# A change to a kernel

A Trainium2 kernel in Tile for eight cores. Each change is traced through the code before it is run; then its result is given, and at the end why.

## The inputs

From the reference program:

~~~python
kernel_name = 'mk_seq_postln_d1_jaxref_r4_5de41b'
~~~

The reference program's inputs, by name, type and shape, before any split over the cores:

~~~text
L0_attn_embedded: bfloat16 [8, 512, 256]
L0_attn_Wq: bfloat16 [256, 256]
L0_attn_bq: bfloat16 [256]
L0_attn_Wk: bfloat16 [256, 256]
L0_attn_bk: bfloat16 [256]
L0_attn_Wv: bfloat16 [256, 256]
L0_attn_bv: bfloat16 [256]
L0_attn_gamma: bfloat16 [256]
L0_attn_beta: bfloat16 [256]
L0_ffn_w1_w: bfloat16 [1024, 256]
L0_ffn_w1_s: bfloat16 [1024]
L0_ffn_w2_w: bfloat16 [1024, 256]
L0_ffn_w2_s: bfloat16 [1024]
L0_ffn_h1_w: bfloat16 [1024, 1024]
L0_ffn_h1_s: bfloat16 [1024]
L0_ffn_h2_w: bfloat16 [1024, 1024]
L0_ffn_h2_s: bfloat16 [1024]
L0_ffn_w3_w: bfloat16 [256, 1024]
L0_ffn_w3_s: bfloat16 [256]
~~~

## The kernel

This version passes the check below.

~~~python
import concourse.bass as bass
from concourse import mybir
from concourse.masks import make_identity
BF = mybir.dt.bfloat16
F32 = mybir.dt.float32
ACT = mybir.ActivationFunctionType
ALU = mybir.AluOpType
AX = mybir.AxisListType
def input_shard_spec():
    return {"L0_attn_embedded": (("core_a", "core_b", "hbm"), None, None)}
def kernel(tc, ins, outs):
    nc = tc.nc
    out = outs[0]
    x_d = ins["L0_attn_embedded"][0]
    SC = 1.0 / float(512.0 ** 0.5)
    EPS = 1e-5
    from contextlib import ExitStack
    with ExitStack() as es:
        cp = es.enter_context(tc.sbuf_pool(name="consts", bufs=1))
        wp = es.enter_context(tc.sbuf_pool(name="weights", bufs=1))
        ap_ = es.enter_context(tc.sbuf_pool(name="acts", bufs=1))
        pp = es.enter_context(tc.sbuf_pool(name="probs", bufs=3))
        tp = es.enter_context(tc.sbuf_pool(name="tmp", bufs=2))
        ps_s = es.enter_context(tc.psum_pool(name="ps_s", bufs=3))
        ps_t = es.enter_context(tc.psum_pool(name="ps_t", bufs=3))
        ps_a = es.enter_context(tc.psum_pool(name="ps_a", bufs=1))
        ps_m = es.enter_context(tc.psum_pool(name="ps_m", bufs=1))
        ET = mybir.EngineType
        es.enter_context(tc.manual_schedule(engines={ET.PE, ET.Activation, ET.DVE, ET.Pool, ET.SP}))
        wqP = wp.tile([128, 2, 16, 32], BF, name="wqP")
        wkP = wp.tile([128, 2, 16, 32], BF, name="wkP")
        nc.gpsimd.memset(wqP[:], 0.0)
        nc.vector.memset(wkP[:], 0.0)
        def wload(name, d, rows, cols):
            t = wp.tile([128, cols // 128, rows], BF, name=name)
            nc.sync.dma_start_transpose(out=t[:], in_=d)
            return t
        xT = wload("xT", x_d, 512, 256)
        wqT = wload("wqT", ins["L0_attn_Wq"][:, :], 256, 256)
        wkT = wload("wkT", ins["L0_attn_Wk"][:, :], 256, 256)
        wvT = wload("wvT", ins["L0_attn_Wv"][:, :], 256, 256)
        w1T = wload("w1T", ins["L0_ffn_w1_w"][:, :], 1024, 256)
        w2T = wload("w2T", ins["L0_ffn_w2_w"][:, :], 1024, 256)
        h1T = wload("h1T", ins["L0_ffn_h1_w"][:, :], 1024, 1024)
        h2T = wload("h2T", ins["L0_ffn_h2_w"][:, :], 1024, 1024)
        w3T = wload("w3T", ins["L0_ffn_w3_w"][:, :], 256, 1024)
        brow = cp.tile([1, 2, 16, 32], BF, name="brow")
        nc.vector.memset(brow[:], 0.0)
        nc.vector.memset(brow[:, 1, :, 16:17], 1.0)
        nc.scalar.dma_start(out=brow[:, 0, :, 0:16], in_=ins["L0_attn_bq"][:].rearrange("(o h d) -> o h d", o=1, d=16))
        nc.scalar.dma_start(out=brow[:, 1, :, 0:16], in_=ins["L0_attn_bk"][:].rearrange("(o h d) -> o h d", o=1, d=16))
        bvr = cp.tile([1, 256], BF, name="bvr")
        nc.scalar.dma_start(out=bvr[:], in_=ins["L0_attn_bv"][:].rearrange("(o c) -> o c", o=1))
        or1 = cp.tile([1, 128], BF, name="or1")
        nc.vector.memset(or1[:], 1.0)
        x_sb = ap_.tile([128, 4, 256], BF, name="x_sb")
        nc.gpsimd.dma_start(out=x_sb[:], in_=x_d.rearrange("(t p) c -> p t c", p=128))
        scr = cp.tile([16, 128], BF, name="scr")
        s1r = cp.tile([128, 1024], BF, name="s1r")
        s2r = cp.tile([128, 1024], BF, name="s2r")
        nc.gpsimd.dma_start(out=s1r[:], in_=ins["L0_ffn_w1_s"][:].partition_broadcast(128))
        nc.gpsimd.dma_start(out=s2r[:], in_=ins["L0_ffn_w2_s"][:].partition_broadcast(128))
        for i, n in enumerate(["h1_s", "h2_s"]):
            nc.gpsimd.dma_start(out=scr[8 * i:8 * i + 8, :], in_=ins["L0_ffn_" + n][:].rearrange("(a b) -> a b", b=128))
        gam = cp.tile([128, 256], BF, name="gam")
        bet = cp.tile([128, 256], BF, name="bet")
        w3s = cp.tile([128, 256], BF, name="w3s")
        nc.gpsimd.dma_start(out=gam[:], in_=ins["L0_attn_gamma"][:].partition_broadcast(128))
        nc.gpsimd.dma_start(out=bet[:], in_=ins["L0_attn_beta"][:].partition_broadcast(128))
        nc.gpsimd.dma_start(out=w3s[:], in_=ins["L0_ffn_w3_s"][:].partition_broadcast(128))
        ident = cp.tile([128, 128], BF, name="ident")
        make_identity(nc, ident[:])
        one1 = cp.tile([1, 1], BF, name="one1")
        nc.vector.memset(one1[:], 1.0)
        mps = [cp.tile([128, 4, 32], BF, name="mpad%d" % i) for i in range(3)]
        for m_ in mps:
            nc.vector.memset(m_[:], 0.0)
        vone = cp.tile([128, 32], BF, name="vone")
        nc.vector.memset(vone[:], 0.0)
        nc.vector.memset(vone[:, 16:17], 1.0)
        mhalf = cp.tile([128, 1], F32, name="mhalf")
        nc.vector.memset(mhalf[:], -0.5)
        def padw(P_, T_, eng):
            o, i = P_[:, :, :, 0:16], T_[:].rearrange("p a (h d) -> p a h d", d=16)
            if eng is nc.scalar:
                eng.copy(o, i)
            else:
                eng.tensor_copy(o, i)
        bps = ps_m.tile([128, 8], F32, name="mm")
        for j in range(2):
            for g in range(4):
                nc.tensor.matmul(bps[:, 4 * j + g:4 * j + g + 1],
                                 brow[:, j, 4 * g:4 * g + 4, :].rearrange("p h d -> p (h d)"), one1[:],
                                 start=True, stop=True)
        bcol = cp.tile([128, 8], F32, name="bcol")
        nc.vector.tensor_copy(bcol[:], bps[:])
        scol = cp.tile([128, 16], F32, name="scol")
        def mk_scol():
            sps = ps_m.tile([128, 16], BF, name="mm")
            nc.tensor.transpose(sps[:], scr[:], ident[0:16, 0:16])
            nc.vector.tensor_copy(scol[:], sps[:])
        qT = ap_.tile([128, 4, 512], BF, name="qT")
        kT = ap_.tile([128, 4, 512], BF, name="kT")
        qA = ap_.tile([128, 4, 512], BF, name="qA")
        vF = ap_.tile([128, 4, 16, 32], BF, name="vF")
        vZ = ap_.tile([128, 4, 16, 32], BF, name="vZ")
        nc.gpsimd.memset(vF[:], 0.0)
        nc.gpsimd.memset(vF[:, :, :, 16:17], 1.0)
        nc.gpsimd.memset(vZ[:], 0.0)
        def proj_qk(dst, wP, j, g, pool, nm, eng):
            p = pool.tile([128, 512], F32, name=nm)
            for a in range(2):
                nc.tensor.matmul(p[:], wP[:, a, 4 * g:4 * g + 4, :].rearrange("p h d -> p (h d)"), xT[:, a, :],
                                 start=(a == 0), stop=(a == 1))
            bias = bcol[:, 4 * j + g:4 * j + g + 1]
            if eng is nc.scalar:
                nc.scalar.activation(dst[:, g, :], p[:], ACT.Identity, bias=bias)
            else:
                nc.vector.tensor_scalar(out=dst[:, g, :], in0=p[:], scalar1=bias, scalar2=None, op0=ALU.add)
        def proj_v(kt):
            p = ps_t.tile([128, 256], F32, name="st")
            for a in range(2):
                nc.tensor.matmul(p[:], xT[:, a, kt * 128:(kt + 1) * 128], wvT[:, a, :], start=(a == 0), stop=False)
            nc.tensor.matmul(p[:], or1[:], bvr[:], start=False, stop=True)
            nc.scalar.copy(vF[:, kt, :, 0:16], p[:].rearrange("p (h d) -> p h d", d=16))
            nc.gpsimd.tensor_copy(vZ[:, kt, :, 0:16], vF[:, kt, :, 0:16])
        def s_head(u, hh):
            g, qt = divmod(u, 4)
            r = slice(32 * hh, 32 * hh + 32)
            s = ps_s.tile([128, 512], F32, name="s")
            nc.tensor.matmul(s[:], qT[r, g, qt * 128:(qt + 1) * 128], kT[r, g, :], start=True, stop=True)
            nc.vector.tensor_reduce(out=mps[u % 3][:, hh, 16:17], in_=s[:], axis=AX.X, op=ALU.max, negate=True)
        def q_part(u):
            g, qt = divmod(u, 4)
            c = slice(qt * 128, qt * 128 + 128)
            p = ps_m.tile([128, 128], F32, name="mm")
            nc.tensor.matmul(p[:], mps[u % 3][:].rearrange("p h d -> p (h d)"), ident[:], start=True, stop=False)
            nc.tensor.matmul(p[:], ident[:], qT[:, g, c], start=False, stop=True)
            nc.scalar.copy(qA[:, g, c], p[:])
        avs = [None] * 4
        Ps = {}
        def t_head(u, hh):
            g, qt = divmod(u, 4)
            c = slice(qt * 128, qt * 128 + 128)
            if hh == 0:
                Ps[u] = pp.tile([128, 4, 4, 128], BF, name="P")
            r = slice(32 * hh, 32 * hh + 32)
            st = ps_t.tile([128, 4, 128], F32, name="st")
            for kt in range(4):
                nc.tensor.matmul(st[:, kt, :], kT[r, g, kt * 128:(kt + 1) * 128], qA[r, g, c], start=True, stop=True)
            nc.scalar.activation(Ps[u][:, hh], st[:], ACT.Exp, scale=SC)
        Pms = {}
        def mask(u):
            g, qt = divmod(u, 4)
            Pms[u] = pp.tile([128, 4, 128], BF, name="Pm")
            nc.gpsimd.affine_select(out=Pms[u][:], in_=Ps[u][:, :, qt, :], pattern=[[0, 4], [-1, 128]],
                                    compare_op=ALU.is_ge, fill=0.0, base=0, channel_multiplier=1)
        def av_part(u):
            g, qt = divmod(u, 4)
            if qt == 0:
                avs[g] = ps_a.tile([128, 512], F32, name="av")
            av = avs[g]
            c = slice(qt * 128, qt * 128 + 128)
            P, Pm = Ps.pop(u), Pms.pop(u)
            mms = [(kt, "F" if kt > qt else "1", False) for kt in range(4)] + [(qt, "Z", True)]
            for n, (kt, w, masked) in enumerate(mms):
                for hh in range(4):
                    r = slice(32 * hh, 32 * hh + 32)
                    W = vone[:] if w == "1" else (vF if w == "F" else vZ)[:, kt, 4 * g + hh, :]
                    nc.tensor.matmul(av[r, c], W, Pm[:, hh, :] if masked else P[:, hh, kt, :],
                                     start=(n == 0), stop=(n == 4), skip_group_check=True)
        x1 = ap_.tile([128, 4, 256], BF, name="x1")
        x1T = ap_.tile([128, 2, 512], BF, name="x1T")
        xb = ap_.tile([128, 4, 256], F32, name="xb")
        def stats(src):
            st6 = tp.tile([128, 6], F32, name="st6")
            mv = tp.tile([128, 2], F32, name="mv")
            rs = tp.tile([128, 1], F32, name="rs")
            nc.vector.bn_stats(st6[:], src)
            nc.vector.bn_aggr(mv[:], st6[:])
            nc.vector.tensor_scalar(out=rs[:], in0=mv[:, 1:2], scalar1=EPS, scalar2=None, op0=ALU.add)
            nc.gpsimd.tensor_tensor(out=rs[:], in0=rs[:], in1=mhalf[:], op=ALU.pow)
            return mv, rs
        def z_steps(g):
            fast = g in (1, 3)
            T = {}
            def tr():
                T["zt"] = tp.tile([128, 16, 32], F32, name="zt")
                nc.vector.transpose(out=T["zt"][:], in_=avs[g][:].rearrange("p (t j) -> p j t", j=16))
            def rec():
                T["rd"] = tp.tile([128, 16, 1], F32, name="rd")
                nc.vector.reciprocal(T["rd"][:], T["zt"][:, :, 16:17])
            eng = nc.vector if fast else nc.gpsimd
            def mul():
                T["y"] = tp.tile([128, 16, 16], F32, name="y")
                eng.tensor_tensor(out=T["y"][:], in0=T["zt"][:, :, 0:16], in1=T["rd"][:].to_broadcast([128, 16, 16]), op=ALU.mult)
                T["yf"] = T["y"][:].rearrange("p j d -> p (j d)")
            def add():
                eng.tensor_tensor(out=T["yf"], in0=T["yf"], in1=x_sb[:, g, :], op=ALU.add)
            def mkstats(key, nm):
                def bn():
                    T["st6"] = tp.tile([128, 6], F32, name="st6")
                    nc.vector.bn_stats(T["st6"][:], T[key])
                def agg():
                    T["mv"] = tp.tile([128, 2], F32, name="mv")
                    nc.vector.bn_aggr(T["mv"][:], T["st6"][:])
                def rs():
                    T["rs"] = tp.tile([128, 1], F32, name="rs")
                    nc.vector.tensor_scalar(out=T["rs"][:], in0=T["mv"][:, 1:2], scalar1=EPS, scalar2=None, op0=ALU.add)
                    nc.gpsimd.tensor_tensor(out=T["rs"][:], in0=T["rs"][:], in1=mhalf[:], op=ALU.pow)
                def nmr():
                    T["nm"] = tp.tile([128, 1], F32, name="nm")
                    nc.vector.scalar_tensor_tensor(out=T["nm"][:], in0=T["mv"][:, 0:1], scalar=-1.0, in1=T["rs"][:],
                                                   op0=ALU.mult, op1=ALU.mult)
                return [bn, agg, rs] + ([nmr] if nm else [])
            def yn():
                T["yn"] = tp.tile([128, 256], F32, name="yn")
                T["ynf"] = T["yn"][:]
            def n1f():
                yn()
                nc.vector.scalar_tensor_tensor(out=T["ynf"], in0=T["yf"], scalar=T["mv"][:, 0:1], in1=gam[:],
                                               op0=ALU.subtract, op1=ALU.mult)
            def n2f():
                nc.vector.scalar_tensor_tensor(out=T["ynf"], in0=T["ynf"], scalar=T["rs"][:], in1=xb[:, g, :],
                                               op0=ALU.mult, op1=ALU.add)
            def n3f():
                nc.vector.tensor_scalar(out=x1[:, g, :], in0=T["ynf"], scalar1=T["mv"][:, 0:1], scalar2=T["rs"][:],
                                        op0=ALU.subtract, op1=ALU.mult)
            def n1s():
                yn()
                nc.scalar.activation(T["ynf"], T["yf"], ACT.Identity, bias=T["nm"][:], scale=T["rs"][:])
            def n2s():
                nc.gpsimd.tensor_tensor(out=T["ynf"], in0=T["ynf"], in1=gam[:], op=ALU.mult)
                nc.gpsimd.tensor_tensor(out=T["ynf"], in0=T["ynf"], in1=xb[:, g, :], op=ALU.add)
            def n3s():
                nc.scalar.activation(x1[:, g, :], T["ynf"], ACT.Identity, bias=T["nm"][:], scale=T["rs"][:])
            def pt():
                T["p"] = ps_m.tile([128, 2, 128], BF, name="mm")
                for a in range(2):
                    nc.tensor.transpose(T["p"][:, a, :], x1[:, g, a * 128:(a + 1) * 128], ident[:])
            def cp_():
                nc.scalar.copy(x1T[:, :, g * 128:(g + 1) * 128], T["p"][:])
            def nop():
                pass
            if fast:
                return [tr, rec, mul, add] + mkstats("yf", False) + [n1f, n2f] + mkstats("ynf", False) + [n3f, pt, cp_]
            return ([tr, rec, mul, add, nop, nop] + mkstats("yf", True) + [nop, n1s, n2s, nop, nop]
                    + mkstats("ynf", True) + [nop, n3s, nop, pt, cp_])
        hA = ap_.tile([128, 8, 512], BF, name="hA")
        hB = ap_.tile([128, 8, 512], BF, name="hB")
        mine = ap_.tile([128, 4, 256], BF, name="mine")
        w1S = wp.tile([128, 2, 1024], BF, name="w1S")
        w2S = wp.tile([128, 2, 1024], BF, name="w2S")
        def l1(tk, ots, pool, nm):
            w = tk.stop - tk.start
            n = len(ots)
            T = {}
            def mm():
                T["ab"] = pool.tile([128, 2, n, w], F32, name=nm)
                for j, W in enumerate((w1S, w2S)):
                    for i, ot in enumerate(ots):
                        for a in range(2):
                            nc.tensor.matmul(T["ab"][:, j, i, :], W[:, a, ot * 128:ot * 128 + 128], x1T[:, a, tk],
                                             start=(a == 0), stop=(a == 1))
            def act():
                T["t"] = tp.tile([128, n, w], F32, name="si", bufs=3)
                nc.scalar.activation(T["t"][:], T["ab"][:, 0], ACT.Tanh, scale=0.5)
                T["b"] = tp.tile([128, n, w], BF, name="sb", bufs=3)
                nc.scalar.activation(T["b"][:], T["ab"][:, 1], ACT.Copy, scale=0.5)
            def dve():
                T["u"] = tp.tile([128, n, w], BF, name="su", bufs=3)
                nc.vector.scalar_tensor_tensor(out=T["u"][:], in0=T["t"][:], scalar=1.0, in1=T["ab"][:, 0],
                                               op0=ALU.add, op1=ALU.mult)
            def pool_():
                nc.gpsimd.tensor_tensor(out=hA[:, ots[0]:ots[0] + n, tk], in0=T["u"][:], in1=T["b"][:], op=ALU.mult)
            return [mm, act, dve, pool_]
        def hid(f, src, W, dst, so, o2):
            tk = slice(f * 256, f * 256 + 256)
            p = ps_t.tile([128, 2, 256], F32, name="st")
            for i in range(2):
                ot = 2 * o2 + i
                for k in range(8):
                    nc.tensor.matmul(p[:, i, :], W[:, k, ot * 128:ot * 128 + 128], src[:, k, tk], start=(k == 0), stop=(k == 7))
            for i in range(2):
                ot = 2 * o2 + i
                nc.scalar.activation(dst[:, ot, tk], p[:, i, :], ACT.Gelu, scale=scol[:, so + ot:so + ot + 1])
        w3S = wp.tile([128, 8, 256], BF, name="w3S")
        def w3_mm(o, g, ks):
            if ks[0] == 0:
                nc.tensor.matmul(o[:], ident[:], x1[:, g, :], start=True, stop=False)
            for k in ks:
                nc.tensor.matmul(o[:], hA[:, k, g * 128:g * 128 + 128], w3S[:, k, :], start=False, stop=(k == 7))
        def w3_fin(os_, gs):
            st6 = [tp.tile([128, 6], F32, name="st6") for _ in gs]
            mv = [tp.tile([128, 2], F32, name="mv") for _ in gs]
            rs = [tp.tile([128, 1], F32, name="rs") for _ in gs]
            R = range(len(gs))
            for i in R:
                nc.vector.bn_stats(st6[i][:], os_[i][:])
            for i in R:
                nc.vector.bn_aggr(mv[i][:], st6[i][:])
            for i in R:
                nc.vector.tensor_scalar(out=rs[i][:], in0=mv[i][:, 1:2], scalar1=EPS, scalar2=None, op0=ALU.add)
            for i in R:
                nc.gpsimd.tensor_tensor(out=rs[i][:], in0=rs[i][:], in1=mhalf[:], op=ALU.pow)
            for i in R:
                nc.vector.tensor_scalar(out=mine[:, gs[i], :], in0=os_[i][:], scalar1=mv[i][:, 0:1], scalar2=rs[i][:],
                                        op0=ALU.subtract, op1=ALU.mult)
        every = ap_.tile([128, 8, 4, 256], BF, name="every")
        def send(g0, n):
            dst = every[:, :, g0:g0 + n, :]
            with tc.collective(replica_groups=[list(range(8))], shared_outs=[dst], sems=1) as cc:
                (recv,) = cc.sems
                cc.remote_dma_broadcast_einops(dst.rearrange("p r t c -> p r (t c)"),
                                               mine[:, g0:g0 + n, :].rearrange("p t c -> p (t c)"),
                                               remote_sem=recv, repeat="R p f -> S p R f")
                cc.wait_inc(recv, 16, acquire=[dst])
            for g in range(g0, g0 + n):
                nc.sync.dma_start(out=out[:, 128 * g:128 * g + 128, :].rearrange("r p c -> p r c"), in_=every[:, :, g, :])
        padw(wqP, wqT, nc.vector)
        padw(wkP, wkT, nc.scalar)
        proj_qk(qT, wqP, 0, 0, ps_s, "s", nc.scalar)
        proj_qk(kT, wkP, 1, 0, ps_t, "st", nc.vector)
        for hh in range(4):
            s_head(0, hh)
        proj_v(0)
        for hh in range(4):
            s_head(1, hh)
            if hh == 0:
                q_part(0)
            if hh == 1:
                proj_v(1)
        later = [[] for _ in range(64 + 40)]
        for i, kt in ((0, 2), (2, 3)):
            later[i].append(lambda kt=kt: proj_v(kt))
        for i, g in ((3, 1), (14, 2), (30, 3)):
            later[i].append(lambda g=g: proj_qk(qT, wqP, 0, g, ps_t, "st", nc.scalar))
            later[i + 2].append(lambda g=g: proj_qk(kT, wkP, 1, g, ps_t, "st", nc.scalar))
        later[22].append(mk_scol)
        for q in range(8):
            j, a, hf = q // 4, (q // 2) % 2, q % 2
            later[2 + 3 * q].append(lambda j=j, a=a, c=slice(512 * hf, 512 * hf + 512): nc.gpsimd.tensor_tensor(
                out=(w1S, w2S)[j][:, a, c], in0=(w1T, w2T)[j][:, a, c], in1=(s1r, s2r)[j][:, c], op=ALU.mult))
        for g in range(4):
            later[12 * g].append(lambda g=g: nc.gpsimd.tensor_tensor(
                out=xb[:, g, :], in0=x_sb[:, g, :], in1=bet[:], op=ALU.add))
        for k2 in range(4):
            later[40 + 6 * k2].append(lambda k2=k2: nc.gpsimd.tensor_tensor(
                out=w3S[:, 2 * k2:2 * k2 + 2, :], in0=w3T[:, 2 * k2:2 * k2 + 2, :],
                in1=w3s[:].rearrange("p (o c) -> p o c", o=1).to_broadcast([128, 2, 256]), op=ALU.mult))
        zend = []
        for g in range(4):
            base = 4 * (4 * g + 4) + 3
            st = z_steps(g)
            if (base + len(st) - 2) % 4 == 0:
                st.insert(-2, lambda: None)
            for i, f in enumerate(st):
                later[base + i].append(f)
            zend.append(base + i)
        for g in range(2):
            for p in range(4):
                for i, f in enumerate(l1(slice(128 * g, 128 * g + 128), [2 * p, 2 * p + 1], ps_t, "st")):
                    later[zend[g] + 2 + 3 * p + i].append(f)
        for u in range(17):
            for h in range(4):
                if u + 2 < 16:
                    s_head(u + 2, (h + 2) % 4)
                if u < 16:
                    t_head(u, h)
                if h == 2 and u > 0:
                    av_part(u - 1)
                if h == 1 and u + 1 < 16:
                    q_part(u + 1)
                if h == 3 and u < 16:
                    mask(u)
                for f in later[4 * u + h]:
                    f()
        for l in later[68:]:
            for f in l:
                f()
        def l1b(o2):
            A, B = [l1(slice(256, 512), [2 * o2 + i], ps_s, "s") for i in range(2)]
            for a, b in zip(A, B):
                a()
                b()
        for o2 in range(4):
            hid(0, hA, h1T, hB, 0, o2)
        l1b(0)
        for o2 in range(4):
            hid(0, hB, h2T, hA, 8, o2)
            if o2 < 3:
                l1b(o2 + 1)
        hid(1, hA, h1T, hB, 0, 0)
        oA = [ps_s.tile([128, 256], F32, name="s") for _ in range(2)]
        for t in range(2):
            w3_mm(oA[t], t, range(8))
        w3_fin(oA, [0, 1])
        send(0, 2)
        for o2 in range(1, 4):
            hid(1, hA, h1T, hB, 0, o2)
        for o2 in range(4):
            hid(1, hB, h2T, hA, 8, o2)
        oB = [ps_s.tile([128, 256], F32, name="s") for _ in range(2)]
        for t in range(2):
            w3_mm(oB[t], 2 + t, range(6))
        for t in range(2):
            w3_mm(oB[t], 2 + t, range(6, 8))
        w3_fin(oB, [2, 3])
        send(2, 1)
        send(3, 1)
~~~

## The check

Each version is built for the chip and then run in the instruction-level simulator with its race detector on. The run must end, and the outputs must be finite and agree with the reference within bounds. A version can fail by a data race, a semaphore race, a deadlock, NaN or inf, wrong values, a read of memory that it has not written, or a refusal by the build. The simulator fills memory that was never written with NaN and refuses most reads of bytes that still belong to an earlier tile. Tile gives a tile its slot at its first write; tiles of one tag take their slots in the order in which the code first writes them, while other ready work may be reordered; a deadlock over slots is found when the kernel is built.

## Change 1, to the kernel above

~~~diff
--- before.py
+++ after.py
@@ -19,7 +19,7 @@
         cp = es.enter_context(tc.sbuf_pool(name="consts", bufs=1))
         wp = es.enter_context(tc.sbuf_pool(name="weights", bufs=1))
         ap_ = es.enter_context(tc.sbuf_pool(name="acts", bufs=1))
-        pp = es.enter_context(tc.sbuf_pool(name="probs", bufs=3))
+        pp = es.enter_context(tc.sbuf_pool(name="probs", bufs=4))
         tp = es.enter_context(tc.sbuf_pool(name="tmp", bufs=2))
         ps_s = es.enter_context(tc.psum_pool(name="ps_s", bufs=3))
         ps_t = es.enter_context(tc.psum_pool(name="ps_t", bufs=3))
@@ -72,7 +72,7 @@
         make_identity(nc, ident[:])
         one1 = cp.tile([1, 1], BF, name="one1")
         nc.vector.memset(one1[:], 1.0)
-        mps = [cp.tile([128, 4, 32], BF, name="mpad%d" % i) for i in range(3)]
+        mps = [cp.tile([128, 4, 32], BF, name="mpad%d" % i) for i in range(4)]
         for m_ in mps:
             nc.vector.memset(m_[:], 0.0)
         vone = cp.tile([128, 32], BF, name="vone")
@@ -129,12 +129,12 @@
             r = slice(32 * hh, 32 * hh + 32)
             s = ps_s.tile([128, 512], F32, name="s")
             nc.tensor.matmul(s[:], qT[r, g, qt * 128:(qt + 1) * 128], kT[r, g, :], start=True, stop=True)
-            nc.vector.tensor_reduce(out=mps[u % 3][:, hh, 16:17], in_=s[:], axis=AX.X, op=ALU.max, negate=True)
+            nc.vector.tensor_reduce(out=mps[u % 4][:, hh, 16:17], in_=s[:], axis=AX.X, op=ALU.max, negate=True)
         def q_part(u):
             g, qt = divmod(u, 4)
             c = slice(qt * 128, qt * 128 + 128)
             p = ps_m.tile([128, 128], F32, name="mm")
-            nc.tensor.matmul(p[:], mps[u % 3][:].rearrange("p h d -> p (h d)"), ident[:], start=True, stop=False)
+            nc.tensor.matmul(p[:], mps[u % 4][:].rearrange("p h d -> p (h d)"), ident[:], start=True, stop=False)
             nc.tensor.matmul(p[:], ident[:], qT[:, g, c], start=False, stop=True)
             nc.scalar.copy(qA[:, g, c], p[:])
         avs = [None] * 4
@@ -242,10 +242,12 @@
                 nc.scalar.copy(x1T[:, :, g * 128:(g + 1) * 128], T["p"][:])
             def nop():
                 pass
+            N = [nop]
             if fast:
-                return [tr, rec, mul, add] + mkstats("yf", False) + [n1f, n2f] + mkstats("ynf", False) + [n3f, pt, cp_]
-            return ([tr, rec, mul, add, nop, nop] + mkstats("yf", True) + [nop, n1s, n2s, nop, nop]
-                    + mkstats("ynf", True) + [nop, n3s, nop, pt, cp_])
+                return ([tr, rec, mul, add] + mkstats("yf", False) + N + [n1f, n2f] + mkstats("ynf", False) + N * 2
+                        + [n3f] + N * 3 + [pt, cp_])
+            return ([tr, rec, mul, add] + N * 3 + mkstats("yf", True)[:3] + N + mkstats("yf", True)[3:] + N + [n1s, n2s] + N * 4
+                    + mkstats("ynf", True)[:3] + N + mkstats("ynf", True)[3:] + N + [n3s] + N * 2 + [pt, cp_])
         hA = ap_.tile([128, 8, 512], BF, name="hA")
         hB = ap_.tile([128, 8, 512], BF, name="hB")
         mine = ap_.tile([128, 4, 256], BF, name="mine")
@@ -326,10 +328,11 @@
         proj_v(0)
         for hh in range(4):
             s_head(1, hh)
-            if hh == 0:
+            if hh == 1:
                 q_part(0)
-            if hh == 1:
                 proj_v(1)
+        s_head(2, 0)
+        s_head(2, 1)
         later = [[] for _ in range(64 + 40)]
         for i, kt in ((0, 2), (2, 3)):
             later[i].append(lambda kt=kt: proj_v(kt))
@@ -337,20 +340,18 @@
             later[i].append(lambda g=g: proj_qk(qT, wqP, 0, g, ps_t, "st", nc.scalar))
             later[i + 2].append(lambda g=g: proj_qk(kT, wkP, 1, g, ps_t, "st", nc.scalar))
         later[22].append(mk_scol)
-        for q in range(8):
-            j, a, hf = q // 4, (q // 2) % 2, q % 2
-            later[2 + 3 * q].append(lambda j=j, a=a, c=slice(512 * hf, 512 * hf + 512): nc.gpsimd.tensor_tensor(
+        for q in range(16):
+            j, a, hf = q // 8, (q // 4) % 2, q % 4
+            later[2 + 2 * q].append(lambda j=j, a=a, c=slice(256 * hf, 256 * hf + 256): nc.gpsimd.tensor_tensor(
                 out=(w1S, w2S)[j][:, a, c], in0=(w1T, w2T)[j][:, a, c], in1=(s1r, s2r)[j][:, c], op=ALU.mult))
         for g in range(4):
             later[12 * g].append(lambda g=g: nc.gpsimd.tensor_tensor(
                 out=xb[:, g, :], in0=x_sb[:, g, :], in1=bet[:], op=ALU.add))
-        for k2 in range(4):
-            later[40 + 6 * k2].append(lambda k2=k2: nc.gpsimd.tensor_tensor(
-                out=w3S[:, 2 * k2:2 * k2 + 2, :], in0=w3T[:, 2 * k2:2 * k2 + 2, :],
-                in1=w3s[:].rearrange("p (o c) -> p o c", o=1).to_broadcast([128, 2, 256]), op=ALU.mult))
+        def fold3(k):
+            nc.gpsimd.tensor_tensor(out=w3S[:, k, :], in0=w3T[:, k, :], in1=w3s[:], op=ALU.mult)
         zend = []
         for g in range(4):
-            base = 4 * (4 * g + 4) + 3
+            base = 4 * (4 * g + 5) + 1
             st = z_steps(g)
             if (base + len(st) - 2) % 4 == 0:
                 st.insert(-2, lambda: None)
@@ -361,23 +362,27 @@
             for p in range(4):
                 for i, f in enumerate(l1(slice(128 * g, 128 * g + 128), [2 * p, 2 * p + 1], ps_t, "st")):
                     later[zend[g] + 2 + 3 * p + i].append(f)
-        for u in range(17):
+        assert len(later) > max(zend)
+        for u in range(18):
             for h in range(4):
-                if u + 2 < 16:
-                    s_head(u + 2, (h + 2) % 4)
+                si_ = 4 * u + h + 10
+                if si_ < 64:
+                    s_head(si_ // 4, si_ % 4)
                 if u < 16:
                     t_head(u, h)
-                if h == 2 and u > 0:
-                    av_part(u - 1)
+                if h == 0 and u > 1:
+                    av_part(u - 2)
                 if h == 1 and u + 1 < 16:
                     q_part(u + 1)
                 if h == 3 and u < 16:
                     mask(u)
                 for f in later[4 * u + h]:
                     f()
-        for l in later[68:]:
-            for f in l:
-                f()
+        fl = [f for l in later[72:] for f in l]
+        def nxt(n):
+            for _ in range(n):
+                if fl:
+                    fl.pop(0)()
         def l1b(o2):
             A, B = [l1(slice(256, 512), [2 * o2 + i], ps_s, "s") for i in range(2)]
             for a, b in zip(A, B):
@@ -385,6 +390,9 @@
                 b()
         for o2 in range(4):
             hid(0, hA, h1T, hB, 0, o2)
+            nxt(5 if o2 < 3 else 99)
+        for k in range(8):
+            fold3(k)
         l1b(0)
         for o2 in range(4):
             hid(0, hB, h2T, hA, 8, o2)
~~~

### Trace

1. The diff, hunk by hunk.
   - `probs` bufs 3→4 (tags `P`, `Pm`).
   - `mps` 3→4 tiles; `s_head` and `q_part` index `u % 4`.
   - `z_steps` gets more `nop` entries; `mkstats("yf", True)` is called twice and sliced.
   - The prelude moves `q_part(0)` and adds `s_head(2, 0)` and `s_head(2, 1)`.
   - The w1S/w2S folds become 16 pieces of 256 columns; the w3S fold becomes `fold3(k)`, called later.
   - `base` becomes `4 * (4 * g + 5) + 1`.
   - The main loop runs 18 trips, scores run 10 heads ahead, and `av_part(u - 2)` runs at h == 0.
   - The flush of `later[68:]` becomes list `fl`, drained by `nxt` between the `hid(0, hA, ...)` calls.

2. Space. A `P` tile is 4·4·128·2 = 4096 B per partition and a `Pm` tile 1024 B, so probs grows 5120 B; the new `mpad` adds 256 B. Weights come to about 65 KiB, acts about 64 KiB, probs 20 KiB, consts about 10 KiB and tmp under 20 KiB. That is about 180 KiB, against the roughly 208 KiB usable that the Trainium skill's SBUF page gives. Space is no issue.

3. Score heads. The prelude issues heads 0 to 9, and the loop uses `si_ = 4 * u + h + 10`, so it starts at head 10 and ends at 63 in step 53. No head is skipped or doubled. The heads of unit v fall in steps 4v−10 to 4v−7, and `q_part(v)` in step 4v−3. Is a `mps` tile overwritten too early? Unit v+4 begins at step 4v+6, after `q_part(v)`, so it is not.

4. Do the heads find qT and kT written? For g=1, kT is projected in `later[5]` and `s_head(4, 0)` is issued in step 6. For g=2 these are 16 and 22; for g=3, 32 and 38. Every projection precedes its first read. The last V tile, kt=3, comes in `later[2]`, and `av_part(0)` in step 8.

5. The `P` slots. `Ps[u]` is first written in step 4u and last read by `av_part(u)` in step 4u+8, where `t_head(u+2, 0)` has already allocated. Three are live against four slots.

6. The single `av` bank. `av_part(4g+3)` is in step 16g+20, `tr` is at base 16g+21, and the next group's first write is in step 16g+24. For g=3 the last `av_part(15)` is in step 68 and `tr` is in `later[69]`. The bank is read before it is reallocated.

7. Lengths of the z chains. Fast: 4+3+1+2+3+2+1+3+2 = 21. Slow: 4+3+3+1+1+1+2+4+3+1+1+1+2+1+2 should place `pt` from the list itself: `n1s` at index 13, second `bn` at 19, `n3s` at 25, `pt` at 28, `cp_` at 29, so the length is 30. The bases are 21, 37, 53 and 69. The insertion test gives 49 % 4 = 1 for g0, 56 % 4 = 0 for g1 (insert, length 22), 81 % 4 = 1 for g2 and 88 % 4 = 0 for g3 (insert). So `zend` = 50, 58, 82, 90, and the assertion holds with length 104.

8. The single `mm` slot. Could `q_part` fall between `pt` and `cp_`? For g0 they are in steps 49 and 50, for g1 in 57 and 58, and `q_part` at h == 1 precedes the `later` entries of its step. The pairs of g2 and g3 are in `fl`, where no `q_part` remains. No slot cycle arises here.

9. The two-slot tmp tags. `rs` is first written by g0 at 30 and 42 and by g1 at 43 and 49. The tile of 30 is last read by `n1s` at 34, and that of 42 by `n3s` at 46, both before reuse. For g2 and g3 the pattern shifts by 32: 62, 74, 75, 81, with g2's `n3s` at 78. The sliced `mkstats` calls share the same `T`, so `nmr` reads the right tiles.

10. The l1 chains and tag `st`. For g0, mm is at 52, 55, 58, 61; for g1, at 60, 63, 66, 69. Each tile is held until `dve`, two steps later. In step 62 the tiles of 60 and 61 plus one `t_head` tile fill all three slots; then the `dve` of 62 frees one. The offset of 8 between the chains matches the former 44 and 52, so pressure is unchanged.

11. What of the last l1 chain? It is placed at `zend[g] + 2 + 3 * p + i` with g=1, p=3: 58 + 2 + 9 = 69. So `mm` is in 69, `act` in 70, `dve` in 71 and `pool_` in 72. The loop `for u in range(18)` covers steps 0 to 71. Hence `pool_` lands in `fl = [f for l in later[72:] for f in l]`. Before the change zend[1] was 50, this `pool_` was in 64, and everything left was flushed before the hidden layer.

12. Who reads the bytes that `pool_` writes? It does `out=hA[:, ots[0]:ots[0] + n, tk]` with ots [6, 7] and tk 128 to 256. The first call after the loop is `hid(0, hA, h1T, hB, 0, 0)`, with tk 0 to 256 and `for k in range(8)` reading `src[:, k, tk]`. Its k=6 and k=7 matmuls read exactly those columns.

13. Does a drain come between? The order is `hid(0, hA, h1T, hB, 0, o2)` and then `nxt(5 if o2 < 3 else 99)`, so nothing is popped before the first `hid`. In `later[72]` g2's `bn` and g3's `add` come first and `pool_` third, so it runs in the first `nxt(5)`, just after o2=0. Could the Pool engine get there sooner? Dependencies follow traced order: the matmul is an earlier reader and `pool_` a later writer, so the write is made to wait for the read.

14. Had anything else written `hA[:, 6:8, 128:256]`? No memset covers hA; `hid(0, hB, h2T, hA, ...)` and `l1b` come later. The other l1 chains write other blocks or columns 0 to 128. The bytes are unwritten and hold NaN. Contracting over k carries NaN into tokens 128 to 255 of output tiles 0 and 1.

15. The rest. The folds finish by step 32, before the first l1 in 52. `fold3` covers k 0 to 7 before any `w3_mm`. The g2 and g3 entries are drained by `nxt(99)` before `l1b(0)` reads x1T columns 256 to 512.

16. One fault stands, certain on every schedule: the first hidden-layer matmuls read hA blocks 6 and 7, columns 128 to 255, before their only earlier producer is issued. The forecast is a read of never-written memory; its nearest alternative label is the NaN that this read yields.

Verdict before the run: it reads memory that it has not written, or goes out of bounds (chance of passing: 4 in 100).

### Result

The version read memory that it had not written, or went out of bounds.

~~~text
concourse.bass_interp.WorkerFailure: Worker process crashed during simulation: 1 (exit code 1), 2 (exit code 1), 3 (exit code 1), 4 (exit code 1), 5 (exit code 1), 6 (exit code 1), 7 (exit code 1), 8 (exit code 1)
Worker 1 raised RuntimeError: Attempt to read data for sbuf tensor hA_212 (id: 45) accessed memory that's partially uninitialized
(The other workers' errors are in this exception's `raised`, and on stderr.)
~~~

## Trying a fix

Steps 11 to 14 already found this: worker 1's partially uninitialized `hA_212` (id 45) is `hA`, whose blocks 6 and 7, columns 128 to 255, await the `pool_` of step 72. That step must be issued before the first `hid`.

~~~diff
--- before.py
+++ after.py
@@ -384,4 +384,5 @@
                 if fl:
                     fl.pop(0)()
+        nxt(len(later[72]))
         def l1b(o2):
             A, B = [l1(slice(256, 512), [2 * o2 + i], ps_s, "s") for i in range(2)]
~~~

Draining the 3 entries of `later[72]` issues g2's `bn`, g3's `add` and the last `pool_` before any `hid`, so all of `hA[:, :, 0:256]` has a producer. The other 28 of 31 entries keep their order and still end at `nxt(99)`, before `l1b(0)`. No tile or byte is added, and the two-slot tmp tags see the same sequence. The remaining risk is an overlooked slot cycle or hidden read, which seems small. Chance of passing: 92 in 100.

The patched version passed the check.

The pass confirms that issuing the three entries of `later[72]` before the first `hid` closes the fault; the patched version was not run on a chip. It cures the fault and keeps the change's hunks, though none was tested alone. It gives up the place of these three entries behind the first `hid`; only `pool_` had to move. Putting `nxt` ahead of `hid` inside that loop would be another place.

## Why change 1 failed

The rule that decides the case, that never-written bytes may as a rule not be read, comes from the check and its message.

A chip could not be relied on for right values either (not run): by the code, the matmul consumes whatever `hA`'s bytes held before.

The trace in hindsight. The forecast was right, by the true cause; steps 11 to 13 decided it. Recounting gives the chain lengths 30, 22, 30, 22 and `zend` 50, 58, 82, 90.

One slip, in step 12: the matmuls "read exactly those columns". They read columns 0 to 255; only 128 to 255 of blocks 6 and 7 were unwritten, which fits "partially".

The NaN spread in step 14 was not reached, since the simulator refused the read. The failing version got through the build and crashed in simulation, so the build had found neither a slot deadlock nor a lack of space in it. Its result does not settle the other ordering checks of steps 3 to 10; the patched version passes with those lines unchanged.

To carry over. When a change lengthens chains placed by step number and drains the remainder lazily, compute the step of each producer's write and check that it is issued before the first read of the bytes that it writes.
